# A change to a kernel

A Trainium2 kernel in raw Bass. Each change is traced through the code before it is run; then its result is given, and at the end why.

## The inputs

From the reference program:

~~~python
kernel_name = 'mk_decoder_postln_d2_seqx_r4_39d455'
~~~

The reference program's inputs, by name, type and shape:

~~~text
x: float32 [8, 256, 256]
ctx_768: float32 [8, 77, 192]
L0_attn_W_in: float32 [1024, 256]
L0_attn_conv_w: float32 [512, 4]
L0_attn_conv_b: float32 [512]
L0_attn_W_xproj: float32 [544, 512]
L0_attn_D: float32 [512]
L0_attn_W_out: float32 [256, 512]
L0_xattn_Wq: float32 [256, 1024]
L0_xattn_Wk: float32 [192, 1024]
L0_xattn_Wv: float32 [192, 1024]
L0_xattn_Wo: float32 [1024, 256]
L0_xattn_bo: float32 [256]
L0_ffn_w12: float32 [8, 512, 256]
L0_ffn_w3: float32 [8, 256, 256]
L0_ffn_shared_w1: float32 [1024, 256]
L0_ffn_shared_w2: float32 [1024, 256]
L0_ffn_shared_w3: float32 [256, 1024]
L0_ffn_router_w: float32 [8, 256]
L0_ffn_expert_bias: float32 [8]
L1_attn_w_qkv: float32 [768, 256]
L1_attn_w_out: float32 [256, 256]
L1_attn_b_out: float32 [256]
L1_xattn_Wq: float32 [256, 1024]
L1_xattn_Wk: float32 [192, 1024]
L1_xattn_Wv: float32 [192, 1024]
L1_xattn_Wo: float32 [1024, 256]
L1_xattn_bo: float32 [256]
L1_ffn_g_info: float32 [12, 2, 256]
L1_ffn_W_qkv: float32 [256, 768]
L1_ffn_W_proj: float32 [256, 256]
L1_ffn_b_proj: float32 [256]
~~~

## The kernel

This version passes the check below. Parts that the changes do not touch are left out, as marked.

~~~python
from contextlib import ExitStack
from itertools import chain
import numpy as np
import concourse.bass as bass
from concourse import mybir
F32 = mybir.dt.float32
F32R = mybir.dt.float32r
BF16 = mybir.dt.bfloat16
F16 = mybir.dt.float16
U32 = mybir.dt.uint32
LIFT = float(10 * np.log(2.0))
ALU = mybir.AluOpType
# ... lines 13 to 15 left out
P = 128
B, S, D, CK, CD = 8, 256, 256, 77, 192
H = 16
NE = 8
REG = 5
# ... lines 21 to 27 stand in the diff
LAY1F = [("wkv", 3072), ("bao", 256), ("bo", 256), ("fb", 256), ("g", 256)]
LAYR = [("rw", 16), ("rb", 8)]
LAYC = [("ident", 128), ("ones", 128), ("ropec", 32), ("ropes", 32), ("tri", 64), ("vm", 16), ("vmi", 16), ("half", 32), ("lift", 1),
        ("upper", 128), ("k256", 8), ("iota", 23)]
NS = 4
NU = NE + NS
NT = 23
# ... lines 35 to 38 left out
    at, out = 0, {}
# ... lines 40 to 43 left out
P0, N0 = places(LAY0)
# ... lines 45 to 53 left out
    def at(self, *step):
        return self.sem, self.value[step]
    def up(self, *step):
        self.n += 1
        assert self.value[step] == self.n, (step, self.n)
        return self.sem
class Stream:
    pass
# ... lines 62 to 67 left out
def cols(t, *idx):
    return tuple(v[idx] for v in t)
def mm3(pe, o, l, r, start, stop):
    pe.matmul(o, l[0], r[0], start=start, stop=False)
    pe.matmul(o, l[0], r[1], start=False, stop=False)
    return pe.matmul(o, l[1], r[0], start=False, stop=stop)
def pause(n):
    for _ in range(n):
        yield
def in_turn(first, second, steps, after):
    done, live = 0, True
    for j in range(4 * steps + 1):
        while live and done < steps * (j // steps) + after[j % steps]:
            live = next(first, first) is not first
            done += 1
        next(second, None)
    for _ in chain(first, second):
        pass
# ... lines 86 to 94 left out
def together(gens):
    for _ in beside(gens):
        pass
def program(nc, x_in, ctx_in, w0_in, w0f_in, wu_in, wr_in, w1_in, w1f_in, const_in, out, keep, xs, ys):
    es = ExitStack()
    with es:
        def sb(name, n, dt=F32, scope=es):
            return scope.enter_context(nc.sbuf_tensor(name, [P, n], dt))
        def sem(name):
            return es.enter_context(nc.semaphore(name))
# ... lines 105 to 119 left out
        streams = []
        for i in range(2):
# ... lines 122 to 124 left out
            st.ps = es.enter_context(nc.psum_tensor(f"ps{i}", [P, 2048], F32))
# ... lines 126 to 132 left out
        def bank(st, i, n=512):
            return st.ps[:, 512 * i:512 * i + n]
# ... lines 135 to 137 left out
        w0, w0_raw = weights("w0", N0, ph1)
# ... lines 139 to 146 left out
        for st in streams:
# ... lines 148 to 179 left out
        w0_lo_v = Signal(sem("w0_lo_v"), [("win",), ("wz",)])
# ... lines 181 to 185 left out
        gate_pe = Signal(sem("gate_pe"), [*[("sc", q) for q in range(4)], ("turned",), ("slots",)])
        gate_act = Signal(sem("gate_act"), [("th", q) for q in range(4)])
        gate_dve = Signal(sem("gate_dve"), [("x",), ("sc",), ("v",), *[(f"{w}{q}",) for q in range(4) for w in ("c", "t", "a", "r")], ("M",), ("four",),
# ... lines 189 to 192 left out
        pick = Signal(sem("choose"), [(k,) for k in range(12)])
        pick_pe = Signal(sem("choose_pe"), [("rows",), ("all",)])
# ... lines 195 to 239 left out
        MOE = [(n, k) for n in range(NS) for k in range(2)]
# ... lines 241 to 260 left out
        r_pe = Signal(sem("r_pe"), [("xT", 0), ("xT", 1), *routed(("h1", 0), ("h2", 0), ("xT", 2), ("dn", -1)), ("dn", NT - 1)])
        r_act = Signal(sem("r_act"), [("w", 0), ("xT", 0), ("xT", 1), ("w", 1), ("w", 2), *routed(("silu", 0), ("hi", 0), ("xT", 2), ("w", 3))])
        r_dve = Signal(sem("r_dve"), [("w", 0), ("xT", 0), ("xT", 1), ("w", 1), ("w", 2), *routed(("h", 0), ("lo", 0), ("xT", 2), ("y", -1), ("w", 3)), ("y", NT - 1)])
        r_pool = Signal(sem("r_pool"), [("w", j) for j in TILES])
        for st in streams:
            i, bs = st.i, st.batches
            st.l0_pe = Signal(sem(f"l0_pe{i}"), steps(["xT", "xb", "z", "proj", "bc", "y"], bs))
            st.l0_act = Signal(sem(f"l0_act{i}"), steps(["xT", "xb", "z", "xc", "xr", "B", "abs", "exp", "ln", "y"], bs))
            st.l0_dve = Signal(sem(f"l0_dve{i}"), steps(["z0", "xT", *CONV, "xr", "Bc", "g", "sp", "dl", "yf", "y", *LN], bs))
# ... lines 270 to 277 left out
            st.moe_act = Signal(sem(f"moe_act{i}"), [(b, "xT") for b in bs] + [(*t, s) for t in MOE for s in ("silu", "hi")])
# ... lines 279 to 367 left out
        counts, slot, picked = rt[:, 512:648], rt[:, 648:776], rt[:, 776:904]
# ... lines 369 to 390 left out
        def ln_room(st, room=None):
# ... lines 392 to 399 left out
        def last_x0(eng):
            for st in streams:
                eng.wait_ge(*st.x_dve[0].at(st.batches[-1], "ln"))
        def last_moe(eng):
            eng.wait_ge(*r_pe.at("dn", NT - 1))
            for st in streams:
                eng.wait_ge(*st.n_dve.at(st.batches[0], "ln"))
            eng.wait_ge(*w1s["lo"].at("wp"))
        def last_x1(eng):
            for st in streams:
                eng.wait_ge(*st.x_pe[1].at(st.batches[-1], "y"))
        def last_q(eng):
            for st in streams:
                eng.wait_ge(*st.q_dve.at(st.batches[-1], "sim"))
                eng.wait_ge(*st.q_act.at(st.batches[-1], "c2"))
                eng.wait_ge(*st.q_pool.at(st.batches[-1], "bias"))
# ... lines 416 to 418 left out
        def _(sp):
# ... lines 420 to 429 left out
            sp.dma_start(ctxT[:, 0:3 * B * CP], ctx_in).then_inc(d_ctx, 16)
# ... lines 431 to 453 left out
            sp.wait_ge(*gate_dve.at("idx"))
# ... lines 455 to 505 left out
            for n in range(3):
                for st in streams:
                    b = st.batches[n]
                    sp.wait_ge(*st.f_dve.at(b, "v"))
                    sp.dma_start(f_views(st, b).rawf, keep[b + 2]).then_inc(d_raw[st.i], 16)
            for n in range(4):
                for st in streams:
                    b = st.batches[n]
# ... lines 514 to 518 left out
        def _(pe):
# ... lines 520 to 538 left out
            def l0(st, b):
# ... lines 540 to 547 left out
                pe.wait_ge(*w0_lo_v.at("win"))
                for c in range(4):
                    for k in range(2):
                        m = mm3(pe, st.ps[:, 1024 + c * 256:1280 + c * 256], cols(v.win, A, k, slice(c * 128, (c + 1) * 128)), cols(xT, A, k), k == 0, k == 1)
                m.then_inc(sig.up(b, "xb"), 1)
                yield
                pe.wait_ge(*w0_lo_v.at("wz"))
                for c in range(4):
                    for k in range(2):
                        m = mm3(pe, st.ps[:, c * 256:256 + c * 256], cols(v.wz, A, k, slice(c * 128, (c + 1) * 128)), cols(xT, A, k), k == 0, k == 1)
                m.then_inc(sig.up(b, "z"), 1)
                yield
                pe.wait_ge(*st.l0_dve.at(b, "xr"))
                pe.wait_ge(*st.l0_act.at(b, "z"))
# ... lines 562 to 572 stand in the diff
                pe.matmul(st.ps[:, 0:256], ones[0:16, :], v.Bc[0:16, :], start=True, stop=True).then_inc(sig.up(b, "bc"), 1)
                yield
                if b < 2:
# ... lines 576 to 590 left out
                pe.wait_ge(*w0_lo_p.at("wout"))
                for j in range(2):
                    for k in range(4):
                        m = mm3(pe, bank(st, 3)[:, j * 256:(j + 1) * 256], cols(v.yr, A, k, slice(j * 128, (j + 1) * 128)), cols(v.wout, A, k), k == 0, k == 3)
                m.then_inc(sig.up(b, "y"), 1)
            def xattn(st, b, L):
# ... lines 597 to 599 left out
                if not L:
                    pe.wait_ge(*w0_lo_p.at("wo"))
# ... lines 602 to 615 left out
                for i in range(2):
                    if i:
                        yield
                    for c in range(4):
                        for k in range(2):
                            m = mm3(pe, pair(st, i)[:, c * 256:(c + 1) * 256], cols(v.wq, A, k, slice((4 * i + c) * 128, (4 * i + c + 1) * 128)), cols(xT, A, k), k == 0, k == 1)
# ... lines 622 to 647 left out
                for g in G4:
# ... lines 649 to 652 left out
                    elif g == 2:
# ... lines 654 to 658 left out
                    if g:
                        if g == 1:
                            pe.wait_ge(*dve_.at(b, "u3"))
                        elif g == 3:
# ... lines 663 to 669 left out
                for c in range(8):
# ... lines 671 to 673 left out
                    for j in range(2):
                        m = mm3(pe, bank(st, j)[:, 0:256], cols(v.OT, A, c, slice(j * 128, (j + 1) * 128)), cols(v.wo, A, c), c == 0, c == 7)
                m.then_inc(sig.up(b, "y"), 1)
            def x0_all(st):
                for b in st.batches:
# ... lines 679 to 684 left out
            together([x0_all(st) for st in streams])
            last_x0(pe)
            def route(st):
                for b in st.batches:
# ... lines 689 to 692 left out
            together([route(st) for st in streams])
            for st in streams:
                pe.wait_ge(*st.moe_dve.at(st.batches[-1], "xT"))
            pe.wait_ge(*rw["lo"].at("rw"))
            for q in range(4):
                for k in range(2):
                    m = mm3(pe, bank(streams[q // 2], 2 + q % 2)[0:8, :], cols(rw2, A, k), tuple(w[:, k, 512 * q:512 * (q + 1)] for w in xTall), k == 0, k == 1)
                m.then_inc(gate_pe.up("sc", q), 1)
            def turn_scores():
                pe.wait_ge(*gate_act.at("th", 3))
                for t in range(16):
# ... lines 704 to 712 stand in the diff
                    pe.matmul(og[:, :, i + 1:4, :], ones, cg[:, :, i:i + 1, :].to_broadcast([P, 4, 3 - i, 8]), start=False, stop=False)
                for g in range(3):
                    pe.matmul(o[:, 32 * g + 32:128], ones, fours[:, 8 * g:8 * g + 8].unsqueeze(1).to_broadcast([P, 12 - 4 * g, 8]), start=False, stop=g == 2)
                for g in range(4):
                    m = pe.matmul(o[:, 128:136], ones, fours[:, 8 * g:8 * g + 8], start=g == 0, stop=g == 3)
                m.then_inc(gate_pe.up("slots"), 1)
            def down(st, n, k, turn):
                pr = (turn) % 2
# ... lines 721 to 723 left out
                for t in range(4):
                    for c in range(2):
                        m = mm3(pe, pair(st, pr)[:, 256 * t:256 * (t + 1)], cols(hr, A, c, slice(128 * t, 128 * (t + 1))), cols(dn, A, c), c == 0, c == 1)
                m.then_inc(st.moe_pe.up(n, k, "dn"), 1)
            def moe(st):
# ... lines 729 to 738 stand in the diff
                    for c in range(4):
# ... lines 740 to 749 stand in the diff
                            pe.wait_ge(*st.moe_dve.at(*prev[0:2], "acc"))
                        for q in range(2):
                            m = mm3(pe, bank(st, 2 * pr + c % 2), cols(up, A, q, slice(128 * c, 128 * (c + 1))),
                                    tuple(w[:, q, 512 * half:512 * (half + 1)] for w in xTall), q == 0, q == 1)
                        if c == 1:
# ... lines 755 to 762 stand in the diff
                st = streams[j % 2]
                pe.wait_ge(d_xs[j % 3], 16 * (j // 3 + 1))
# ... lines 765 to 772 left out
            def up_of(j):
# ... lines 774 to 778 left out
                for i, h in enumerate(("h1", "h2")):
                    if j < 2 and i == 0:
                        pe.wait_ge(*st.moe_act.at(NS - 1, 1, "silu"))
                    elif j < 2:
                        pe.wait_ge(*st.moe_dve.at(NS - 1, 1, "acc"))
                    elif i == 0:
                        pe.wait_ge(*r_dve.at("lo", j - 2))
                    for c in range(2):
                        for q in range(2):
                            m = mm3(pe, bank(st, 1 + i)[:, 256 * c:256 * (c + 1)], cols(up, A, q, slice(256 * i + 128 * c, 256 * i + 128 * (c + 1))), cols(rxT[j % 2], A, q), q == 0, q == 1)
                    m.then_inc(r_pe.up(h, j), 1)
            def down_of(j):
# ... lines 791 to 796 left out
                for t in range(2):
                    for c in range(2):
                        m = mm3(pe, bank(st, 3)[:, 256 * t:256 * (t + 1)], cols(hr, A, c, slice(128 * t, 128 * (t + 1))), cols(dn, A, c), c == 0, c == 1)
# ... lines 800 to 803 left out
            for j in TILES:
                up_of(j)
                if j + 2 < NT:
# ... lines 807 to 809 left out
            down_of(NT - 1)
            last_moe(pe)
            def qkv(st, b, w, sig, dve_):
                xT = xT_of(st, 3)
                pe.wait_ge(*dve_.at(b, "xT"))
                for j in range(2):
                    for k in range(2):
                        mm3(pe, bank(st, 2 + j), cols(xT, A, k, slice(j * 128, (j + 1) * 128)), cols(w, A, k, slice(0, 512)), k == 0, k == 1)
                for j in range(2):
                    for k in range(2):
                        m = mm3(pe, bank(st, 1)[:, j * 256:(j + 1) * 256], cols(xT, A, k, slice(j * 128, (j + 1) * 128)), cols(w, A, k, slice(512, 768)), k == 0, k == 1)
# ... lines 821 to 875 left out
            def a1(st, b):
# ... lines 877 to 882 left out
                else:
                    pe.wait_ge(*r_dve.at("y", NT - 1))
# ... lines 885 to 934 left out
            tp(top[0:2, 0:128], ext).then_inc(pick_pe.up("rows"), 1)
            pe.wait_ge(*pick_max.at("wide"))
            tp(top[:, 128:130], gsq[0:2, 0:128], 2).then_inc(pick_pe.up("all"), 1)
            def fa(st, b):
# ... lines 939 to 985 left out
                next(nxt, None)
# ... lines 987 to 989 left out
                next(nxt, None)
# ... lines 991 to 1007 left out
            def fa_all(st):
                for b in st.batches:
                    yield from fa(st, b)
                    yield
            together([fa_all(st) for st in streams])
        @block.scalar
        def _(act):
            def copy(o, i):
                return act.activation(o, i, ACT.Copy)
            def turned_x(st, b, hi, pe_, sig):
                act.wait_ge(*pe_.at(b, "xT"))
                copy(hi, k2(bank(st, 0))).then_inc(sig.up(b, "xT"), 1)
            def split0(name):
                a, n = P0[name]
                act.wait_ge(d_w0[name], 16)
                copy(w0[0][:, a:a + n], w0_raw[:, a:a + n]).then_inc(w0_hi.up(name), 1)
            def l0(st, b):
# ... lines 1025 to 1028 left out
                if b == 0:
                    for name in ("win", "wz", "wxp", "wout"):
# ... lines 1031 to 1033 left out
                copy(v.xb[:, :, 3:259], c4(pair(st, 1))).then_inc(sig.up(b, "xb"), 1)
# ... lines 1035 to 1039 left out
                act.activation(v.xcf, v.xcf, ACT.Silu).then_inc(sig.up(b, "xc"), 1)
                yield
                act.wait_ge(*sig.at(b, "xc"))
# ... lines 1043 to 1049 stand in the diff
                act.wait_ge(*sig.at(b, "abs"))
                act.activation(v.tAf, v.tAf, ACT.Exp, scale=-1.0).then_inc(sig.up(b, "exp"), 1)
                yield
# ... lines 1053 to 1056 left out
                copy(v.yr[0], v.sz).then_inc(sig.up(b, "y"), 1)
                yield
                if b == 0:
                    split0("wq")
                    split0("wo")
                yield
            def xattn(st, b, L):
                v, sig, pe_, dve_ = x_views(st, L), st.x_act[L], st.x_pe[L], st.x_dve[L]
                mix_dve = st.a_dve if L else st.l0_dve
                if L:
                    for i, o in enumerate((bank(st, 0), bank(st, 2))):
                        yield
                        act.wait_ge(*pe_.at(b, f"v{i}"))
                        copy(v.V[:, 512 * i:512 * i + 512], o[0:CK, :]).then_inc(sig.up(b, f"v{i}"), 1)
                    yield
                    act.wait_ge(*st.x_pool[L].at(b, "kz"))
                    for i, o in enumerate((bank(st, 3), bank(st, 1))):
                        act.wait_ge(*pe_.at(b, f"k{i}"))
                        kc = c4(o[:, 0:4 * CW])
                        copy(v.K[0:64, 4 * i:4 * i + 4, 0:CK], kc[0:64, :, 0:CK])
                        copy(v.K[64:128, 4 * i:4 * i + 4, CK:2 * CK], kc[64:128, :, 0:CK]).then_inc(sig.up(b, f"k{i}"), 1)
# ... lines 1078 to 1081 left out
                for i in range(2):
                    yield
                    act.wait_ge(*pe_.at(b, f"q{i}"))
                    copy(v.QT[:, 4 * i:4 * i + 4], c4(pair(st, i))).then_inc(sig.up(b, f"q{i}"), 1)
# ... lines 1086 to 1092 left out
                for g in range(5):
                    yield
                    if g < 4:
# ... lines 1096 to 1098 left out
                        copy(v.PT[g % 2], st.ps[0:CK, 0:1024]).then_inc(sig.up(b, f"t{g}"), 1)
                    yield
                    if g:
                        act.wait_ge(*pe_.at(b, f"o{g - 1}"))
                        copy(v.OT[0][:, 2 * g - 2:2 * g], k2(bank(st, 2 + (g - 1) % 2))).then_inc(sig.up(b, f"o{g - 1}"), 1)
                    yield
            def x0_all(st):
                for b in st.batches:
# ... lines 1107 to 1114 left out
            copy(rwr[0][:, :], part(wr, PR, "rw")).then_inc(rw["hi"].up("rw"), 1)
            def split_unit(n):
# ... lines 1117 to 1121 left out
                copy(uw[i][0][:, :], raw[:, UW * i:UW * (i + 1)]).then_inc(unit["hi"].up(n), 1)
# ... lines 1123 to 1132 left out
            def split_of(j):
# ... lines 1134 to 1143 left out
                copy(ruw[j % 4][0], rraw[r]).then_inc(r_act.up("w", j), 1)
            def turned_tokens(j):
# ... lines 1146 to 1148 left out
                copy(rxT[j % 2][0], k2(bank(streams[j % 2], 0))).then_inc(r_act.up("xT", j), 1)
            def moe(st):
                hf = st.m[2][:, 0:1024]
                for turn, (n, k) in enumerate(MOE):
# ... lines 1153 to 1156 left out
                    if turn:
                        act.wait_ge(*st.moe_dve.at(*MOE[turn - 1], "h"))
                    else:
                        act.wait_ge(*gate_pe.at("turned"))
                    act.activation(hf, pair(st, a), ACT.Silu).then_inc(st.moe_act.up(n, k, "silu"), 1)
# ... lines 1162 to 1164 left out
                    if turn:
                        act.wait_ge(*st.moe_pe.at(*MOE[turn - 1], "dn"))
                    copy(st.r[2][:, 0:1024], pair(st, 1 - a)).then_inc(st.moe_act.up(n, k, "hi"), 1)
# ... lines 1168 to 1171 left out
            def weights1():
# ... lines 1173 to 1175 left out
                for n, a in enumerate(range(0, N1, 960)):
                    copy(w1[0][:, a:a + 960], w1_raw[:, a:a + 960]).then_inc(w1s["hi"].up(a), 1)
# ... lines 1178 to 1180 left out
                copy(wp[0][:, :], wp_raw[:, :]).then_inc(w1s["hi"].up("wp"), 1)
# ... lines 1182 to 1186 left out
            for j in TILES:
# ... lines 1188 to 1193 left out
                act.activation(rhf[s], bank(streams[s], 1), ACT.Silu).then_inc(r_act.up("silu", j), 1)
# ... lines 1195 to 1199 left out
                copy(rh[s][0], bank(streams[s], 2)).then_inc(r_act.up("hi", j), 1)
# ... lines 1201 to 1206 left out
            def attend(st, b, v, sig, pe_):
                for c in range(4):
                    yield
                    act.wait_ge(*pe_.at(b, f"s{c}"))
                    act.activation(v.P, st.ps[:, :], ACT.Exp, scale=0.25).then_inc(sig.up(b, f"e{c}"), 1)
            def turned_heads(st, b, o, i, sig, pe_, step):
                act.wait_ge(*pe_.at(b, "t" + step[1:]))
                copy(o.rearrange("p c n -> p (c n)"), pair(st, i)).then_inc(sig.up(b, step), 1)
            def project_out(st, b, v, sig, pe_):
                act.wait_ge(*pe_.at(b, "oT"))
                copy(v.oT[0], k2(bank(st, 2))).then_inc(sig.up(b, "oT"), 1)
            def a1(st, b):
# ... lines 1219 to 1223 left out
                copy(v.va[:, :, :, 0:16], bank(st, 1).rearrange("p (k h n) -> p k h n", k=2, h=16)).then_inc(sig.up(b, "va"), 1)
# ... lines 1225 to 1236 left out
            def fq(st, b):
# ... lines 1238 to 1243 left out
                for j in range(2):
                    copy(qkv[:, j, 0:512], bank(st, 2 + j)).then_inc(sig.up(b, f"c{j}"), 1)
                copy(qkv[:, :, 512:768], k2(bank(st, 1))).then_inc(sig.up(b, "c2"), 1)
# ... lines 1247 to 1257 left out
            def fa(st, b):
# ... lines 1259 to 1264 left out
                act.activation(v.px, st.ps[:, :].rearrange("p (a n) -> p a n", a=4)[:, :, 0:64], ACT.Exp, scale=0.25).then_inc(sig.up(b, "ex"), 1)
                yield
                act.wait_ge(*pe_.at(b, "xo"))
                copy(v.ox_[:, :, 0:8], bank(st, 0)[:, 0:32].rearrange("p (c n) -> p c n", c=4)).then_inc(sig.up(b, "xo"), 1)
# ... lines 1269 to 1280 left out
            def early(st, b):
# ... lines 1282 to 1284 left out
                copy(v.qT[:, 0:2, :], bank(st, 3).rearrange("p (c n) -> p c n", c=2)).then_inc(sig.up(b, "Tqa"), 1)
# ... lines 1286 to 1289 left out
                copy(v.qT[:, 2:4, :], bank(st, 1).rearrange("p (c n) -> p c n", c=2)).then_inc(sig.up(b, "Tq"), 1)
                act.wait_ge(*pe_.at(b, "xt"))
                copy(v.qx[:, :, 0:8], bank(st, 0)[:, 0:128].rearrange("p (c n) -> p c n", c=4)[:, :, 0:8]).then_inc(sig.up(b, "xe"), 1)
# ... lines 1293 to 1296 left out
            together([fa_all(st) for st in streams])
        @block.vector
        def _(dve):
            def tt(o, a, b_, op):
                return dve.tensor_tensor(o, a, b_, op)
# ... lines 1302 to 1312 left out
            def layernorm(st, b, sig, pool_, ps=None, room=None):
                xb = xb_of(b)
                s6, mv, rs = ln_room(st, room)
                if ps is not None:
                    tt(xb, ps, xb, ALU.add).then_inc(sig.up(b, "add"), 1)
# ... lines 1318 to 1331 left out
            def l0(st, b):
# ... lines 1333 to 1336 left out
                if b == 0:
                    for name in ("win", "wz"):
                        p0, n0 = P0[name]
                        dve.wait_ge(*w0_hi.at(name))
                        tt(w0[1][:, p0:p0 + n0], w0_raw[:, p0:p0 + n0], w0[0][:, p0:p0 + n0].bitcast(F32), ALU.subtract).then_inc(w0_lo_v.up(name), 1)
# ... lines 1342 to 1353 left out
                yield
                dve.wait_ge(*act_.at(b, "xr"))
# ... lines 1356 to 1362 stand in the diff
                xv, xsig, xpe = x_views(st, 0), st.x_dve[0], st.x_pe[0]
                def values(i):
# ... lines 1365 to 1381 left out
                tt(v.tA, v.tA, st.ps[:, 0:256].unsqueeze(1).to_broadcast([P, 4, 256]), ALU.mult).then_inc(sig.up(b, "dl"), 1)
# ... lines 1383 to 1441 left out
            together([x0_all(st) for st in streams])
# ... lines 1443 to 1446 left out
            def route(st):
                for b in st.batches:
                    turned_x(st, b, cols(xTall, A, A, slice(256 * b, 256 * (b + 1))), st.moe_act, st.moe_dve)
                    yield
            together([route(st) for st in streams])
# ... lines 1452 to 1461 left out
            def norm_only(st, b):
                if b >= 2:
                    routed_add(st, b)
                yield from layernorm(st, b, st.n_dve, st.n_pool, room=n_room(st))
                yield
            for t in range(8):
                r = dve.tensor_copy(xc[:, 512 * t:512 * (t + 1)], xres[:, 512 * t:512 * (t + 1)])
            r.then_inc(gate_dve.up("x"), 1)
# ... lines 1470 to 1473 left out
            ts(score, bank(streams[1], 3)[:, 0:128], 0.5, 0.5, ALU.mult, ALU.add).then_inc(gate_dve.up("sc"), 1)
            dve.wait_ge(*gate_dve.at("sc"))
            tt(te(biased), te(score), rb.unsqueeze(1).to_broadcast([P, 16, 8]), ALU.add).then_inc(gate_dve.up("v"), 1)
            dve.wait_ge(*gate_dve.at("v"))
            c1, c2 = (c.rearrange("p (t e f) -> p t e f", t=4, e=8) for c in (cmp1, cmp2))
            def gates(qs):
                for q in qs:
                    v = te(biased)[:, 4 * q:4 * q + 4, :]
                    mine, other = v.unsqueeze(3).to_broadcast([P, 4, 8, 8]), v.unsqueeze(2).to_broadcast([P, 4, 8, 8])
                    if q:
                        dve.wait_ge(*gate_dve.at(f"r{q - 1}"))
                    tt(c2, other, mine, ALU.is_equal).then_inc(gate_dve.up(f"c{q}"), 1)
                    tt(c1, other, mine, ALU.is_gt)
                    dve.wait_ge(*gate_dve.at(f"c{q}"))
                    tt(c2, c2, tri.unsqueeze(1).to_broadcast([P, 4, 8, 8]), ALU.mult).then_inc(gate_dve.up(f"t{q}"), 1)
                    dve.wait_ge(*gate_dve.at(f"t{q}"))
                    tt(cmp1, cmp1, cmp2, ALU.add).then_inc(gate_dve.up(f"a{q}"), 1)
                    dve.wait_ge(*gate_dve.at(f"a{q}"))
                    reduce(rank[:, 32 * q:32 * q + 32], cmp1.rearrange("p (a f) -> p a f", f=8), ALU.add).then_inc(gate_dve.up(f"r{q}"), 1)
            def choose():
                dve.wait_ge(*gate_dve.at("r3"))
                ts(chosen, rank, 2.0, None, ALU.is_lt).then_inc(gate_dve.up("M"), 1)
                dve.wait_ge(*gate_dve.at("M"))
                reduce(fours.rearrange("p (g e) -> p g e", g=4), chosen.rearrange("p (g i e) -> p g e i", g=4, i=4), ALU.add).then_inc(gate_dve.up("four"), 1)
# ... lines 1498 to 1504 stand in the diff
                dve.wait_ge(*sig.at("gt"))
                reduce(ntiles, te(over), ALU.add).then_inc(sig.up("nt"), 1)
# ... lines 1507 to 1519 left out
                ts(ends[:, 8:16], ends[:, 8:16], ends[:, 7:8], None, ALU.add)
                ts(base, ahead[:, 0:8], 256.0, -1.0, ALU.mult, ALU.add).then_inc(sig.up("e2"), 1)
# ... lines 1522 to 1527 stand in the diff
                dve.wait_ge(*sig.at("slot"))
                stt(te(late), te(counts[:, 0:128]), 512.0, step.unsqueeze(1).to_broadcast([P, 16, 8]), ALU.is_gt, ALU.mult)
# ... lines 1530 to 1547 left out
            def down(st, turn):
                n, k = MOE[turn]
                half, pr = st.i + 2 * k, turn % 2
                dve.wait_ge(*st.moe_pe.at(n, k, "dn"))
                if turn > 1:
                    dve.wait_ge(*st.moe_dve.at(*MOE[turn - 2], "acc"))
# ... lines 1554 to 1561 left out
                dve.wait_ge(*r_act.at("xT", j))
                tt(rxT[j % 2][1], k2(bank(streams[j % 2], 0)), rxT[j % 2][0].bitcast(F32), ALU.subtract).then_inc(r_dve.up("xT", j), 1)
# ... lines 1564 to 1573 stand in the diff
                    tt(pair(st, b_), hf, pair(st, b_), ALU.mult).then_inc(st.moe_dve.up(n, k, "h"), 1)
                    if turn == 7 and st.i == 1:
                        turned_tokens(0)
                    dve.wait_ge(*st.moe_act.at(n, k, "hi"))
                    tt(st.r[2][:, 1024:2048], pair(st, b_), st.r[2][:, 0:1024].bitcast(F32), ALU.subtract).then_inc(st.moe_dve.up(n, k, "lo"), 1)
# ... lines 1579 to 1594 stand in the diff
                    dve.wait_ge(d_ys[j % 2], 16 * (j // 2))
                dve.tensor_copy(ry[j % 2], bank(streams[j % 2], 3)).then_inc(r_dve.up("y", j), 1)
            for j in TILES:
                s = j % 2
                dve.wait_ge(*r_pe.at("h2", j))
                dve.wait_ge(*r_act.at("silu", j))
# ... lines 1601 to 1603 left out
                if j + 2 < NT:
                    turned_tokens(j + 2)
                if j:
                    outputs_of(j - 1)
                if j + 3 < NT:
# ... lines 1609 to 1617 stand in the diff
            gvec = part(w1f, P1F, "g")
            tt(gsq, gvec, gvec, ALU.mult).then_inc(gsum.up("sq"), 1)
            dve.wait_ge(*gsum.at("sq"))
            reduce(gg, gsq.rearrange("p (h n) -> p h n", h=16), ALU.add).then_inc(gsum.up("gg"), 1)
            def maxima_of(st, b, v, sig, pe_):
                dve.wait_ge(*st.nm_pool.at("zero"))
                for c in range(4):
                    dve.wait_ge(*pe_.at(b, f"mx{c}"))
                    reduce(v.NM[:, :, :, 16 + c].rearrange("p j a -> p a j"), st.ps[:, :].rearrange("p (a j n) -> p a j n", a=4, j=2),
# ... lines 1627 to 1741 left out
            for st in streams:
                first = front(st, st.i)
# ... lines 1744 to 1760 left out
            dve.wait_ge(*pick_pe.at("rows"))
# ... lines 1762 to 1785 left out
            def fa(st, b):
# ... lines 1787 to 1792 left out
                reduce(v.nx[:, :, 16], st.ps[:, :].rearrange("p (a n) -> p a n", a=4)[:, :, 0:256], ALU.max, negate=True).then_inc(sig.up(b, "nx0"), 1)
# ... lines 1794 to 1810 left out
                dve.reciprocal(v.rx, src[:, :, 16]).then_inc(sig.up(b, "xr"), 1)
                dve.wait_ge(*sig.at(b, "xr"))
# ... lines 1813 to 1830 left out
        def _(pool):
            def split0(name):
                a, n = P0[name]
                pool.wait_ge(*w0_hi.at(name))
                pool.tensor_tensor(w0[1][:, a:a + n], w0_raw[:, a:a + n], w0[0][:, a:a + n].bitcast(F32), ALU.subtract).then_inc(w0_lo_p.up(name), 1)
# ... lines 1836 to 1876 left out
            def x0_all(st):
                for b in st.batches:
# ... lines 1879 to 1883 left out
            pool.memset(ctxT[:, 3 * B * CP:], 0.0).then_inc(ctx_pad.up("pad"), 1)
            pool.wait_ge(d_cst, 16)
            for name in ("wxp", "wout"):
# ... lines 1887 to 1889 left out
            together([x0_all(st) for st in streams])
# ... lines 1891 to 1911 left out
            pool.wait_ge(*gate_dve.at("idx"))
# ... lines 1913 to 1930 left out
            for j in range(1, NT):
                split_of(j)
                if j == NT - 4:
# ... lines 1934 to 1940 stand in the diff
                yield
            together([norm_only(st, st.batches[0]) for st in streams])
            last_moe(pool)
            for i in range(2):
                pool.wait_ge(d_ys[i], 16 * ((NT + 1 - i) // 2))
            pool.wait_ge(d_w1f, 16)
            for st in streams:
                pool.memset(st.sm[:, 128:384], 0.0).then_inc(st.nm_pool.up("zero"), 1)
            def a1(st, b):
# ... lines 1950 to 1953 left out
                if b + 2 < B:
# ... lines 1955 to 1959 left out
                yield from norm_only(st, b + 2) if b + 2 < B else pause(4)
# ... lines 1961 to 1989 left out
            def fq(st, b):
# ... lines 1991 to 1993 left out
                yield from blank(st, b + 2) if b + 2 < B else pause(1)
# ... lines 1995 to 1998 left out
                if b == B - 1:
# ... lines 2000 to 2004 left out
            def second(st):
                for b in st.batches:
# ... lines 2007 to 2012 left out
            together([second(st) for st in streams])
            for n in range(4):
                for st in streams:
                    for _ in layernorm(st, st.batches[n], st.f_dve, st.f_pool):
                        pass
def consts():
    c = np.zeros((P, NC_), np.float32)
# ... lines 2020 to 2022 left out
    put("ident", np.eye(P, dtype=np.float32))
    put("ones", 1.0)
    inv = (1.0 / np.float32(10000.0) ** (np.arange(0, 16, 2, dtype=np.float32) / np.float32(16))).astype(np.float32)
    ang = np.arange(S, dtype=np.float32)[:, None] * inv[None, :]
    cos, sin = np.cos(ang).astype(np.float32), np.sin(ang).astype(np.float32)
    put("ropec", np.concatenate([cos, cos], 1).reshape(2, P, 16).transpose(1, 0, 2).reshape(P, 32))
    put("ropes", np.concatenate([-sin, sin], 1).reshape(2, P, 16).transpose(1, 0, 2).reshape(P, 32))
    put("tri", np.tril(np.ones((8, 8), np.float32), -1).reshape(1, 64))
    valid = np.ones((P, 16), np.float32)
# ... lines 2032 to 2036 left out
    put("upper", np.triu(np.ones((P, P), np.float32)))
    put("k256", 256.0 * np.arange(8, dtype=np.float32))
    put("iota", np.arange(23, dtype=np.float32))
    return c
def kernel(**inputs):
    import concourse.bacc as _bacc
    from concourse.bass_utils import run_bass_kernel_spmd as _run
    a = {k: np.asarray(v) for k, v in inputs.items()}
    def rows(w):
        k, n = w.shape
        return w.reshape(k // P, P, n).transpose(1, 0, 2).reshape(P, -1)
    def all_rows(v):
# ... lines 2049 to 2056 stand in the diff
    w3 = a["L0_ffn_w3"].transpose(0, 2, 1).reshape(NE, 2, P, 256)
    s1 = a["L0_ffn_shared_w1"].T.reshape(2, P, 4, 256)
    s2 = a["L0_ffn_shared_w2"].T.reshape(2, P, 4, 256)
    s12 = np.concatenate([s1, s2], 3).transpose(2, 0, 1, 3)
    s3 = a["L0_ffn_shared_w3"].T.reshape(4, 2, P, 256)
    up = np.concatenate([w12, s12], 0).transpose(2, 0, 1, 3).reshape(P, NU, 1024)
    dn = np.concatenate([w3, s3], 0).transpose(2, 0, 1, 3).reshape(P, NU, 512)
    wu = np.concatenate([up, dn], 2).reshape(P, -1)
    wr = np.concatenate([rows(a["L0_ffn_router_w"].T), all_rows(a["L0_ffn_expert_bias"])], 1)
    w1 = np.concatenate([rows(a["L1_attn_w_qkv"].T), rows(a["L1_attn_w_out"].T), rows(a["L1_xattn_Wq"]), rows(a["L1_xattn_Wo"]),
                         rows(a["L1_ffn_W_qkv"]), rows(a["L1_ffn_W_proj"])], 1)
    w1f = np.concatenate([kv(a["L1_xattn_Wk"], a["L1_xattn_Wv"]), all_rows(a["L1_attn_b_out"]), all_rows(a["L1_xattn_bo"]),
                          all_rows(a["L1_ffn_b_proj"]), all_rows(a["L1_ffn_g_info"][0, 0])], 1)
    cT = a["ctx_768"]
    cT = np.concatenate([cT, cT[:, CK - 1:CK]], 1).reshape(B * CP, CD).T
    none = np.zeros_like(cT[P:CD])
    ctx = np.concatenate([cT[0:P], np.concatenate([cT[P:CD], none], 0), np.concatenate([none, cT[P:CD]], 0)], 1)
    x = a["x"].reshape(16, P, D).transpose(1, 0, 2).reshape(P, -1)
    arrays = {"x_dram": x, "ctx_dram": ctx, "w0_dram": w0, "w0f_dram": w0f, "wu_dram": wu, "wr_dram": wr, "w1_dram": w1,
              "w1f_dram": w1f, "const_dram": consts()}
    arrays = {k: np.ascontiguousarray(v) for k, v in arrays.items()}
    nc = _bacc.Bacc("TRN2", target_bir_lowering=False, num_devices=1)
    args = [nc.dram_tensor(k, v.shape, F32, kind="ExternalInput").ap() for k, v in arrays.items()]
    args.append(nc.dram_tensor("out_dram", (B * S, D), F32, kind="ExternalOutput").ap())
    args.append(nc.dram_tensor("keep_dram", (B, P, 1536), F32, kind="Internal").ap())
    args += [nc.dram_tensor(k, (256 * NT, D), F32, kind="Internal").ap() for k in ("xs_dram", "ys_dram")]
    program(nc, *args)
    r = _run(nc, [arrays], core_ids=[0])
    return r.results[0]["out_dram"].reshape(B, S, D)
~~~

## The check

Each version is built for the chip and then run in the instruction-level simulator with its race detector on. The run must end, and the outputs must be finite and agree with the reference within bounds. A version can fail by a data race, a semaphore race, a deadlock, NaN or inf, wrong values, a read of memory that it has not written, or a refusal by the build. The simulator fills memory that was never written with NaN and refuses most reads of bytes that still belong to an earlier tile. The race detector takes semaphore waits and drains, with what follows from them, as order. Queue order serves between TensorE's matmuls and transposes, except in the row-tile case below; on another engine it does not order a compute instruction's write after an earlier compute instruction's read, whatever the distance. It also counts as data races, when nothing orders them, two engines on one PSUM bank and 32-partition quadrant, reads included; two matmuls from different row tiles of one tiling mode into one bank and quadrant; and two Pool instructions in which different Q7 cores both read or both write the same 16 partitions, the cores being counted from each operand's start partition. A wait on an engine's compute instruction covers its earlier compute instructions. Most reads of SBUF or PSUM bytes last written under another tensor's name are refused, padding included.

## Change 1, to the kernel above

~~~diff
--- before.py
+++ after.py
@@ -21,7 +21,7 @@
 BIG = float(2.0 ** 100)
 EPS = 1e-5
 A = slice(None)
-LAY0 = [("win", 1024), ("wz", 1024), ("wxp", 2176), ("wout", 1024), ("wq", 2048), ("wo", 2048)]
+LAY0 = [("win", 1024), ("wz", 1024), ("wxp", 2240), ("wout", 1024), ("wq", 2048), ("wo", 2048)]
 LAY0F = [("conv", 24), ("bo", 256), ("wkv", 3072)]
 LAY1 = [("wqkv", 1536), ("wao", 512), ("wq", 2048), ("wo", 2048), ("fqkv", 1536)]
 NP = 512
@@ -562,11 +562,10 @@
                 pe.wait_ge(*w0_lo_p.at("wxp"))
                 for c in range(4):
                     for k in range(4):
-                        mm3(pe, st.ps[:, 1024 + c * 256:1280 + c * 256], cols(v.wxp, A, k, slice(32 + c * 128, 160 + c * 128)), cols(v.xr, A, k), k == 0, k == 3)
-                yield
-                for c in range(2):
-                    for k in range(4):
-                        m = mm3(pe, st.ps[:, c * 256:(c + 1) * 256], cols(v.wxp, A, k, slice(16 * c, 16 * c + 128)), cols(v.xr, A, k), k == 0, k == 3)
+                        mm3(pe, st.ps[:, 1024 + c * 256:1280 + c * 256], cols(v.wxp, A, k, slice(48 + c * 128, 176 + c * 128)), cols(v.xr, A, k), k == 0, k == 3)
+                yield
+                for k in range(4):
+                    m = mm3(pe, st.ps[0:48, 0:256], cols(v.wxp, A, k, slice(0, 48)), cols(v.xr, A, k), k == 0, k == 3)
                 m.then_inc(sig.up(b, "proj"), 1)
                 yield
                 pe.wait_ge(*st.l0_dve.at(b, "Bc"))
@@ -704,9 +703,10 @@
                     m = tp(bank(streams[1], 3)[:, 8 * t:8 * t + 8], streams[t // 8].m[2][0:8, 128 * (t % 8):128 * (t % 8 + 1)], 8)
                 m.then_inc(gate_pe.up("turned"), 1)
             def slots_of():
-                o = bank(streams[1], 3)
+                o = bank(streams[0], 1)
                 og = o[:, 0:128].rearrange("p (g i e) -> p g i e", g=4, i=4)
                 cg = chosen.rearrange("p (g i e) -> p g i e", g=4, i=4)
+                pe.wait_ge(*streams[0].moe_act.at(*MOE[0], "silu"))
                 pe.wait_ge(*gate_dve.at("four"))
                 pe.matmul(o[:, 0:128], upper, chosen, start=True, stop=False)
                 for i in range(3):
@@ -729,10 +729,10 @@
                 prev = None
                 for turn, (n, k) in enumerate(MOE):
                     half = st.i + 2 * k
+                    if turn == 1 and st.i == 0:
+                        pe.wait_ge(*gate_dve.at("cp"))
                     if prev is not None:
                         down(st, *prev)
-                    if turn == 1 and st.i == 1:
-                        slots_of()
                     a, b_ = turn % 2, 1 - turn % 2
                     up = tuple(k2(w[:, 0:1024]) for w in uw[n % 2])
                     pe.wait_ge(*unit["lo"].at(n))
@@ -740,10 +740,10 @@
                         pr = a if c < 2 else b_
                         if c == 0 and turn:
                             pe.wait_ge(*st.moe_dve.at(*MOE[turn - 1], "lo"))
-                        elif c == 1 and turn == 1 and st.i == 1:
-                            pe.wait_ge(*gate_dve.at("cp"))
                         elif c >= 2 and turn == 0:
                             pe.wait_ge(*gate_act.at("th", 2 * st.i + c % 2))
+                            if c == 2 and st.i == 0:
+                                turn_scores()
                             if c == 3 and st.i == 1:
                                 pe.wait_ge(*gate_dve.at("sc"))
                         elif c == 2:
@@ -755,8 +755,8 @@
                             m.then_inc(st.moe_pe.up(n, k, "h1"), 1)
                     m.then_inc(st.moe_pe.up(n, k, "h2"), 1)
                     prev = (n, k, a)
-                    if turn == 0 and st.i == 0:
-                        turn_scores()
+                    if turn == 0 and st.i == 1:
+                        slots_of()
                     yield
             together([moe(st) for st in streams])
             def turn_tokens(j):
@@ -1043,7 +1043,7 @@
                 copy(v.xr[0], v.xc).then_inc(sig.up(b, "xr"), 1)
                 yield
                 act.wait_ge(*pe_.at(b, "proj"))
-                copy(v.Bc[0:16, :], st.ps[0:16, 0:256]).then_inc(sig.up(b, "B"), 1)
+                copy(v.Bc[0:16, :], st.ps[32:48, 0:256]).then_inc(sig.up(b, "B"), 1)
                 yield
                 act.activation(v.tAf, pair(st, 1), ACT.Abs).then_inc(sig.up(b, "abs"), 1)
                 yield
@@ -1356,7 +1356,7 @@
                 tt(v.xr[1], v.xc, v.xr[0].bitcast(F32), ALU.subtract).then_inc(sig.up(b, "xr"), 1)
                 yield
                 dve.wait_ge(*act_.at(b, "B"))
-                tt(v.Bc[0:16, :], v.Bc[0:16, :], st.ps[0:16, 256:512], ALU.mult).then_inc(sig.up(b, "Bc"), 1)
+                tt(v.Bc[0:16, :], v.Bc[0:16, :], st.ps[0:16, 0:256], ALU.mult).then_inc(sig.up(b, "Bc"), 1)
                 yield
                 dve.wait_ge(*act_.at(b, "z"))
                 tt(v.szf, v.szf, v.xcf, ALU.mult).then_inc(sig.up(b, "g"), 1)
@@ -1498,7 +1498,8 @@
             def slots():
                 sig = gate_dve
                 dve.wait_ge(*gate_pe.at("slots"))
-                dve.tensor_copy(counts, bank(streams[1], 3)[:, 0:136]).then_inc(sig.up("cp"), 1)
+                dve.tensor_copy(counts, bank(streams[0], 1)[:, 0:136]).then_inc(sig.up("cp"), 1)
+                yield
                 dve.wait_ge(*sig.at("cp"))
                 over, parts = picked[:, 0:64], picked
                 tt(te(over), counts[:, 128:136].unsqueeze(2).to_broadcast([P, 8, 8]), k256.unsqueeze(1).to_broadcast([P, 8, 8]), ALU.is_gt).then_inc(sig.up("gt"), 1)
@@ -1522,6 +1523,7 @@
                 dve.wait_ge(*sig.at("e2"))
                 tt(step, ahead[:, 8:16], ahead[:, 0:8], ALU.subtract)
                 tt(passed.rearrange("p (t e) -> p t e", e=16), ends.unsqueeze(1).to_broadcast([P, NT, 16]), iota.unsqueeze(2).to_broadcast([P, NT, 16]), ALU.is_le).then_inc(sig.up("bs"), 1)
+                yield
                 dve.wait_ge(*sig.at("bs"))
                 ts(step, step, 256.0, -512.0, ALU.mult, ALU.add)
                 tt(te(slot), te(counts[:, 0:128]), base.unsqueeze(1).to_broadcast([P, 16, 8]), ALU.add).then_inc(sig.up("slot"), 1)
@@ -1564,10 +1566,10 @@
             def moe(st):
                 hf = st.m[2][:, 0:1024]
                 for turn, (n, k) in enumerate(MOE):
-                    if turn == 1 and st.i == 1:
-                        slots()
                     if turn:
                         down(st, turn - 1)
+                    if turn == 1:
+                        next(finding, None)
                     b_ = 1 - turn % 2
                     dve.wait_ge(*st.moe_pe.at(n, k, "h2"))
                     dve.wait_ge(*st.moe_act.at(n, k, "silu"))
@@ -1579,16 +1581,18 @@
                     if turn == 6 and st.i == 1:
                         split_of(0)
                     if turn == 0 and st.i == 0:
-                        gates((2, 3))
-                        choose()
-                    yield
-            gates((0, 1))
+                        next(finding)
+                    yield
+            gates(range(4))
+            choose()
+            finding = slots()
             together([moe(st) for st in streams])
             down(streams[0], len(MOE) - 1)
             turned_tokens(1)
             split_of(1)
             down(streams[1], len(MOE) - 1)
             split_of(2)
+            firsts = [norm_only(st, st.batches[0]) for st in streams]
             def outputs_of(j):
                 dve.wait_ge(*r_pe.at("dn", j))
                 if j > 1:
@@ -1609,9 +1613,15 @@
                     split_of(j + 3)
                 if j == NT - 3:
                     routed_add(streams[0], 0)
+                    next(firsts[0])
                 elif j == NT - 2:
+                    next(firsts[0])
+                    next(firsts[0])
                     routed_add(streams[1], 1)
-            together([norm_only(st, st.batches[0]) for st in streams])
+                    next(firsts[1])
+            for first in firsts:
+                for _ in first:
+                    pass
             outputs_of(NT - 1)
             last_moe(dve)
             dve.wait_ge(d_w1f, 16)
@@ -1934,7 +1944,7 @@
                     for i in range(2):
                         pool.wait_ge(d_ys[i], 16 * 8)
                     gather(streams[0], 0)
-                elif j == NT - 3:
+                elif j == NT - 2:
                     gather(streams[1], 1)
             def norm_only(st, b):
                 yield from layernorm(st, b, st.n_dve, st.n_pool, n_room(st))
@@ -2049,8 +2059,10 @@
         return np.broadcast_to(v.reshape(1, -1), (P, v.size))
     def kv(wk, wv):
         return np.concatenate([wk[0:P], wv[0:P], np.concatenate([wk[P:CD], wv[P:CD]], 0)], 1)
+    wxp = a["L0_attn_W_xproj"].T
+    wxp = np.concatenate([wxp[:, 0:16], np.zeros((512, 16), np.float32), wxp[:, 16:]], 1)
     conv = np.concatenate([a["L0_attn_conv_w"], a["L0_attn_conv_b"][:, None], a["L0_attn_D"][:, None]], 1)
-    w0 = np.concatenate([rows(a["L0_attn_W_in"][:512].T), rows(a["L0_attn_W_in"][512:].T), rows(a["L0_attn_W_xproj"].T), rows(a["L0_attn_W_out"].T),
+    w0 = np.concatenate([rows(a["L0_attn_W_in"][:512].T), rows(a["L0_attn_W_in"][512:].T), rows(wxp), rows(a["L0_attn_W_out"].T),
                          rows(a["L0_xattn_Wq"]), rows(a["L0_xattn_Wo"])], 1)
     w0f = np.concatenate([rows(conv), all_rows(a["L0_xattn_bo"]), kv(a["L0_xattn_Wk"], a["L0_xattn_Wv"])], 1)
     w12 = a["L0_ffn_w12"].transpose(0, 2, 1).reshape(NE, 2, P, 512)
~~~

### Trace

1. Hunks in order.
 - `LAY0`: `wxp` 2176 to 2240 floats.
 - PE `l0`: dt slices start at 48; one 48-row group into `st.ps[0:48, 0:256]` replaces two 128-row groups.
 - `slots_of`: moves to `bank(streams[0], 1)` and gains a `silu` wait.
 - PE `moe`: the `cp` wait goes to stream 0, turn 1. `turn_scores()` moves to stream 0, c=2, turn 0. `slots_of()` moves to the end of stream 1, turn 0.
 - ACT and DVE `l0`: reads move to partitions 32:48 and 0:16 of `st.ps`.
 - DVE `slots`: becomes a generator with two yields, reading the new bank. `gates(range(4))` and `choose()` run before the streams.
 - DVE tail: the first layer norms are spread over tiles NT-3 and NT-2.
 - Pool: `gather(streams[1], 1)` moves from NT-3 to NT-2.
 - Host: 16 zero columns are inserted in `wxp`.

2. Projection layout. The old row per k is 2176/4 = 544 = 16 + 16 + 512. The new row is 16 + 16 zeros + 16 + 512 = 560, and 4 × 560 = 2240. The dt slice for c=0 is 48:176 and for c=3 is 432:560, which is the end. `slice(0, 48)` gives first group, zeros and second group in output rows 0:16, 16:32 and 32:48. ACT copies rows 32:48 into `v.Bc[0:16]` and DVE multiplies by rows 0:16. The old code had the first group from ACT and the second from PSUM; the product is commutative, so the value is unchanged.

3. Are the operands legal? The output starts at partition 0 and spans 48. The ACT read starts at 32, a quadrant start, and PSUM reads by ScalarE are allowed. DVE has one PSUM input. K remains 128, so no second row tile arises. Every row read is written by the group, whose k==0 matmul starts it.

4. Does bank 0 collide? ACT waits `proj`, DVE waits `B`, and the `bc` matmul waits `Bc`. PE, ACT, DVE, PE is a chain. Before that group PE still has its wait on `st.l0_act.at(b, "z")`. The `Abs` read of pair 1 comes behind `proj`, which covers the dt matmuls. Growth is 64 floats per copy of `w0`, 256 bytes each; the total cannot be formed from the printed lines.

5. PE, turn 0, stream 0: a=0. c=0 and c=1 fill banks 0 and 1, and `h1` rises. At c=2 `th 0` is awaited, then `turn_scores` awaits `th 3` and transposes into stream 1 bank 3. ACT has read the scores there by `th 3`. ACT `silu` awaits `turned`, so `m[2]` is not overwritten while the transposes read it. The increments on `gate_pe` stay `sc`, `turned`, `slots`.

6. Stream 1, turn 0: c=3 writes bank 3 after `gate_dve sc`, DVE's read of the turned scores. Then `slots_of` writes stream 0 bank 1. Who reads that bank? Only the turn 0 `silu` reads pair 0; `h`, `hi` and `lo` use pair 1. The added wait on `streams[0].moe_act.at(*MOE[0], "silu")` orders the write after that read. The `four` wait covers `chosen`, being on a later DVE instruction.

7. Who next overwrites it? Stream 0, turn 1, starts with `pe.wait_ge(*gate_dve.at("cp"))` before `down`, whose pr is 0 and so hits banks 0 and 1. The DVE copy is complete by then. The removed c=1 wait protected stream 1 bank 3, which no longer holds counts. That bank is guarded by `sc` in turn 0.

8. Could the early `next(finding)` deadlock? DVE, at the end of stream 0 turn 0, awaits `slots`. PE reaches it after stream 1 turn 0, needing unit 0, `th 2`, `th 3`, `sc`, `four` and stream 0 `silu`. None needs DVE work behind the blocked wait, since gates and choose were already issued. PE's `cp` wait is then met.

9. Generator count: segment 1 ends at `cp`, segment 2 at `bs`, segment 3 runs to the end. Calls are stream 0 turn 0, stream 0 turn 1, stream 1 turn 1: three, the last with a default. Each resumed segment opens with a wait, `cp` then `bs`. Segment 3 now also follows DVE `down(st1, 0)`. Old PE issued its `down` for stream 1 before `slots_of`, so that dependence on PE progress already had to be satisfiable. `idx` still comes.

10. Signal order on `gate_dve`: `c0,t0,a0,r0` to `r3`, `M`, `four`, `cp`, `gt` and on. That matches the declared per-q list, so the assertion holds. The waits on `r{q-1}` protect `cmp1` and `cmp2` between quarters, now contiguous.

11. Tail: NT=23. At j=20 DVE does `routed_add(streams[0], 0)` then immediately the first segment of its layer norm. The Trainium skill says a same-engine read after write on VectorE needs a semaphore. Is one present? `norm_only` for b >= 2 calls `routed_add` and enters `layernorm` with no yield between, the same two functions back to back; the ordering must live inside them. The adjacency is no new form.

12. At j=21 two more segments of stream 0 run. One may await Pool's step. Pool enters its `norm_only` after its loop to j=22, so it must finish `split_of(21)`, `gather(streams[1], 1)` and `split_of(22)`. DVE issued its own part up to tile 22 at j=19, and DVE at j=21 has passed `h2` of 21, so unit slot 22%4=2, last used by tile 18, is free or freed by PE without DVE. Pool then serves stream 0 before stream 1. With one Pool step per norm this ends. With two, Pool's round robin would wait for stream 1 while DVE drains stream 0 first. Lines 1318 to 1331 and the Pool `layernorm` are left out. The room is `s6, mv, rs`, which looks like a single reciprocal-root step, but that is not shown.

13. Gather at j=21: DVE's `routed_add(streams[1], 1)` is at j=21, after `h2` of 21, which needs Pool's split of 21 that precedes the gather. No cycle. The wait on 16 × 8 for both `d_ys` was passed earlier on the same Pool queue, by `gather(streams[0], 0)`. The `n_room` address is left out; whether it overlaps a live tile buffer at j=20 and 21 cannot be read.

14. After the loop both generators are drained, before `outputs_of(22)`, and `last_moe` still finds `ln` of both streams. `firsts[1]` starts after `routed_add(streams[1], 1)`.

15. Weighing: projection and slot changes close with explicit waits. The riskiest new access is the write to stream 0 bank 1, closed by the `silu` wait before it and the `cp` wait after it. The remaining doubt is the interleaved norm against Pool, a hang or an overlap in unprinted lines. The forecast is a pass.

Verdict before the run: it passes the check (chance of passing: 77 in 100).

### Result

The version deadlocked.

~~~text
DeadlockException: Deadlock detected!
simulate(): machine quiescent with 14 timeline(s) still parked — deadlock:
  Core 0: DVE waits for PL, PL waits for DVE.
  Core 0: DVE is stuck at I-14198 (TensorScalarPtr, kernel.py:1305): n_pool0 (Sem172) is 1 and must be >= 2. PL I-16284 (TensorTensor, kernel.py:1858) would add 1, but comes 1 instruction after I-16282, where PL is stuck; 6 more instructions would add to it.
  Core 0: PL is stuck at I-16282 (TensorScalarPtr, kernel.py:1855): n_dve1 (Sem201) is 4 and must be >= 5. DVE I-14203 (BNStatsAggregate, kernel.py:1325) would a
~~~

## Trying a fix

Step 12 found it: DVE, draining `firsts[0]` alone, needs `n_pool0` at 2; Pool's next increment of it stands behind its stream 1 step, which needs `n_dve1` at 5, not 4. The message is cut there. Stream 1 must catch up, then `together` alternates as Pool does.

~~~diff
--- before.py
+++ after.py
@@ -1620,7 +1620,7 @@
                     routed_add(streams[1], 1)
                     next(firsts[1])
-            for first in firsts:
-                for _ in first:
-                    pass
+            for _ in range(2):
+                next(firsts[1])
+            together(firsts)
             outputs_of(NT - 1)
             last_moe(dve)
~~~

Stream 0 has run three segments and stream 1 one; two more level them without resuming stream 0. From there `together` restores the alternation of the kernel before the change, so stream 1's aggregate precedes stream 0's blocked instruction. Calling `together` at once would resume stream 0 first and block again. What remains is an overlap of the unprinted `n_room` with a live tile buffer, or a race reported later; both look less likely than a pass. Chance of passing: 83 in 100.

The patched version passed the check.

The pass bears out the cycle, and the patch removes it: two `next(firsts[1])` calls, then `together(firsts)`, suit Pool's alternation. That `together` alone would block again was inferred from left-out generator lines, not run; that two further segments of stream 1 reach its aggregate also rested on left-out lines, and the pass bears it out. Stream 0's uninterrupted drain is given up; the early starts inside the tile loop stay. Pool's `together([norm_only(st, st.batches[0]) for st in streams])` could instead have been changed to serve stream 0 to its end first. The patched version was not run on a chip.

## Why change 1 failed

Two in-order engines that exchange semaphores must serve interleaved streams in compatible orders. The Trainium skill's PSUM page makes the VectorE and GpSimd queues strict FIFO, and its hang guide lists unsatisfiable waits as a cause, so a chip would hang too (not run). Before the change, DVE and Pool both used `together([norm_only(st, st.batches[0]) for st in streams])`, and that match protected these lines.

The trace in hindsight. Step 12 reached the right place and left it. It wrote "With two, Pool's round robin would wait for stream 1 while DVE drains stream 0 first", then preferred "a single reciprocal-root step", a guess drawn from the names `s6, mv, rs` that, as the step itself says, is not shown.

The printed Pool code speaks against relying on that guess: `yield from norm_only(st, b + 2) if b + 2 < B else pause(4)` substitutes four yields for a norm, and `norm_only` has one of its own. Pool's `layernorm` therefore likely yields three times, and under `together` it alternates streams at each. The message refutes the single step: stream 0's norm on DVE needs a second increment of `n_pool0`, and Pool turned to stream 1 after the first.

Step 14 checked that both generators are drained, but not in which order against Pool. Step 15 named the norm against Pool as the doubt that remained, yet forecast a pass. The patched version keeps the early starts, so the fault lay in the order of the drain and not in spreading the norms over the tiles.

To carry over. When a change reorders interleaved generators on one engine, compare the new order with that of the partner engine that exchanges semaphores with them. A printed stand-in such as `pause(4)` hints at how often the partner switches streams.
